# A change to a kernel

A Trainium2 kernel in raw Bass. Each change is traced through the code before it is run; then its result is given, and at the end why.

## The inputs

From the reference program:

~~~python
kernel_name = 'mk_decoder_postln_d1_seqx_r8_ff77a2'
~~~

The reference program's inputs, by name, type and shape:

~~~text
x: float32 [128, 64, 128]
ctx_1024: float32 [128, 64, 128]
L0_attn_W_in: float32 [384, 128]
L0_attn_W_out: float32 [128, 128]
L0_attn_ln_g: float32 [128]
L0_attn_ln_b: float32 [128]
L0_xattn_ln1_g: float32 [128]
L0_xattn_ln1_b: float32 [128]
L0_xattn_ln2_g: float32 [128]
L0_xattn_ln2_b: float32 [128]
L0_xattn_Wq: float32 [128, 1024]
L0_xattn_Wkv: float32 [128, 2048]
L0_xattn_Wo: float32 [1024, 128]
L0_ffn_W1: float32 [8, 128, 512]
L0_ffn_b1: float32 [8, 512]
L0_ffn_W2: float32 [8, 512, 128]
L0_ffn_b2: float32 [8, 128]
L0_ffn_Wg: float32 [128, 8]
L0_ffn_bg: float32 [8]
~~~

## The kernel

This version passes the check below. Parts that the changes do not touch are left out, as marked.

~~~python
import concourse.bass as bass
from concourse import mybir
from contextlib import ExitStack
FFN_ROWS = 256
def ffn_tiles(tokens, experts):
    most = (2 * tokens + experts * (FFN_ROWS - 1)) // FFN_ROWS
    return -(-most // 8) * 8
def decoder_layer(nc, x, ctx_in, w_in, w_out, ln_g, ln_b, ln1_g, ln1_b, ln2_g, ln2_b,
                  w_q, w_kv, w_o, expert_w, w_g, b_g, rot_cos, rot_sin, batch_of, eye,
                  before, expert_ids, region_base, row_ids, tile_ids, x_rows, y_rows, out):
    F32 = mybir.dt.float32
    BF16 = mybir.dt.bfloat16
# ... lines 13 to 17 left out
    B, S, D = x.shape
    P = 128
# ... lines 20 to 22 left out
    HD = 64
    H = w_q.shape[1] // HD
    HH = H // 2
# ... lines 26 to 32 left out
    E = w_g.shape[1]
# ... lines 34 to 36 left out
    T = FFN_ROWS
    TB = T // P
    CAP = N + T
# ... lines 40 to 44 left out
    QS_SCALE = 1.0 / HD ** 0.5
# ... lines 46 to 49 left out
    with ctx:
# ... lines 51 to 54 left out
        def sem(name):
            return ctx.enter_context(nc.semaphore(name))
# ... lines 57 to 69 left out
        score_hi = sb("score_hi", [P, H, D], F32R)
        score_lo = sb("score_lo", [P, H, D], F32R)
        value_w = sb("value_w", [P, H, D])
        win_raw = sb("win_raw", [P, 3, D])
        wout_raw = sb("wout_raw", [P, D])
        wq_raw = sb("wq_raw", [P, H * HD])
        wkv_raw = sb("wkv_raw", [P, 2 * H * HD])
        wo_raw = sb("wo_raw", [P, H // 2, D])
        wqT = sb("wqT", [P, H // 2, D])
        wkT = sb("wkT", [P, H // 2, D])
        wvT = sb("wvT", [P, H // 2, D])
# ... lines 81 to 84 left out
        mv_in = sb("mv_in", [P, 2, 2, 2])
# ... lines 86 to 110 left out
        u_sb = sb("u_sb", [P, 2, 2 * BT, H, S])
        tT = sb("tT", [P, 2, H, P])
# ... lines 113 to 177 left out
        f_x_upper = wq_raw[:].rearrange("p (n t) -> p n t", t=T)[:, 0:2]
        f_w_upper = wkT[:].rearrange("p (q c) d -> p q (c d)", q=2)
        f_xT_hi, f_xT_lo = (w[:].rearrange("p q l s -> p q (l s)") for w in (lT_hi, lT_lo))
        f_w1_hi, f_w1_lo = (w[:].rearrange("p (q h) d -> p q (h d)", q=H // FC)[:, 0:2] for w in (score_hi, score_lo))
        f_h = wkv_raw[:].rearrange("p (q c t) -> p q c t", q=2, t=T)
        f_yb = wqT[:, 0:2 * TB].rearrange("p (q b) d -> p q b d", q=2)
        f_y = wvT[:].rearrange("p (q b) d -> p q b d", q=RING)
# ... lines 185 to 198 left out
        ps_t = pb("ps_t")
        ps_u = pb("ps_u")
        ps_o = pb("ps_o")
# ... lines 202 to 204 left out
        def chain_bank(j):
            return ps_o if j < FILL and j % 2 else ps_a
# ... lines 207 to 220 left out
        F_XT = [ps_o[:, 0:T], ps_a[:, 0:T]]
        F_H = [ps_s, [ps_pT, ps_b]]
        F_Y = [ps_t[:, 0:TB * D], ps_u[:, 0:TB * D]]
        def KVT(j):
            return (ps_pT if 2 <= j < 4 else ps_u)[:, 0:BT * P]
        def U_BANK(n):
            return ps_t if n < 8 and n % 2 else ps_u
        s_norm = sem("s_norm")
        s_rot = sem("s_rot")
        s_lat = sem("s_lat")
        s_gate = sem("s_gate")
        s_place = sem("s_place")
# ... lines 233 to 239 stand in the diff
        prep_ps = sem("prep_ps")
        prep_act = sem("prep_act")
        prep_dve = sem("prep_dve")
        x_in = [sem(f"x_in{q}") for q in range(X_RING)]
        c_in = [sem(f"c_in{q}") for q in range(X_RING)]
        names = """in_stats in_moments in_eps in_rstd x_hat_done c_hat_done xT_ps xnT_done qkv_ps qkv_done sq_done
        qk_eps qk_rstd rot_turned rot_cosed rot_done kvp_done pick_done at_ps yT_done wo_ps
        neg_top_done g_lat_set kv_ps z1_done z1_stats z1_moments z1_eps z1_rstd x1_done l_hat_done
        kv_done kvT_ps kvT_done lT_done u_ps u_done s_ps max_done exp_done inv_done p_done pT_ps pT_done
        t_ps t_done o_ps z2_done z2_stats z2_moments z2_eps z2_rstd x2_done
        x2T_ps x2T_done gate_ps logits_done gexp_done top_done top_at_done den_i_done
        weight_done atf_done picked_done mask_done seen_done rows_kept rids_kept rank_ps pos_all_done pos_sel_done pos_f_done
        pos_done pad_ready cnt_ps tab tab_base tab_ready f_xT_ps f_x_upper_done f_xT_done f_w_upper_done f_w1_hi_done f_w1_lo_done f_h_ps f_h_done f_y_ps f_yb_done f_id_done f_y_done
        e_sum_done e_z_done e_stats e_moments e_eps e_rstd e_nm_done e_out_done""".split()
        (in_stats, in_moments, in_eps, in_rstd, x_hat_done, c_hat_done, xT_ps, xnT_done, qkv_ps, qkv_done, sq_done,
         qk_eps, qk_rstd, rot_turned, rot_cosed, rot_done, kvp_done, pick_done, at_ps, yT_done, wo_ps,
         neg_top_done, g_lat_set, kv_ps, z1_done, z1_stats, z1_moments, z1_eps, z1_rstd, x1_done, l_hat_done,
         kv_done, kvT_ps, kvT_done, lT_done, u_ps, u_done, s_ps, max_done, exp_done, inv_done,
# ... lines 258 to 262 left out
         e_moments, e_eps, e_rstd, e_nm_done, e_out_done) = [sem(n) for n in names]
        s_out = [sem("s_out0"), sem("s_out1")]
        x_routed = [sem("x_routed0"), sem("x_routed1")]
        pad_filled = sem("pad_filled")
        f_in = [sem(f"f_in{q}") for q in range(RING)]
        fw_in = [sem(f"fw_in{q}") for q in range(W_RING)]
        y_routed = [sem(f"y_routed{q}") for q in range(RING)]
        e_in = [sem(f"e_in{q}") for q in range(RING)]
        def count(n):
            return max(n, 0) if isinstance(n, int) else n
# ... lines 273 to 291 left out
            return not isinstance(t, int) or 0 <= t + lag < NT
        def unit_on(t, k):
            return not isinstance(t, int) or 0 <= 4 * t + k < UNITS * NT
        def pair_on(t, p):
            return on(t, 2 - p)
        def one(t):
            return bass.ds(t, 1)
        banks = [ps_s[0], ps_s[1], ps_pT, ps_b, ps_t]
        BANKS = len(banks)
        def turned_jobs(raw, lo, dst):
            return [("t", [raw[:, lo + (4 * g + c) * P:lo + (4 * g + c + 1) * P] for c in range(4)],
                     dst[:, 4 * g:4 * g + 4].rearrange("p c d -> p (c d)")) for g in range(2)]
# ... lines 304 to 314 stand in the diff
            return prep_act, ACT_JOBS.index(at) + 1
        block = ctx.enter_context(nc.Block())
        @block.sync
        def _(sp):
            def load(j):
                q = j % X_RING
                sp.wait_ge(z1_done, count(j - (X_RING - 1)))
                sp.wait_ge(c_hat_done, count(j - (X_RING - 1)))
                sp.dma_start(x_raw[:, q:q + 1, :], x_t[one(j), :, :].rearrange("t p d -> p t d")).then_inc(x_in[q], 16)
# ... lines 324 to 335 stand in the diff
            sp.dma_start(tids[:], tile_ids).then_inc(s_place, 16)
            sp.wait_ge(pad_ready, 2)
            pad_rows = pad_row[:].rearrange("p (o d) -> p o d", o=1).to_broadcast([P, TB, ROW])
            sp.dma_start(x_rows[E * CAP:E * CAP + T, :].rearrange("(b p) d -> p b d", p=P), pad_rows).then_inc(pad_filled, 16)
            load(4)
            load(5)
            def period(t, c):
                if on(t, 6):
                    load(t + 6)
            periods(sp, period)
            sp.wait_ge(tab_ready, 1)
            for e in range(E // 2):
                at = sp.value_load(pad_i[0:1, e:e + 1], min_val=0, max_val=E * CAP - T)
                sp.dma_start(x_rows[bass.ds(at, T), :].rearrange("(b p) d -> p b d", p=P), pad_rows).then_inc(pad_filled, 16)
            AHEAD = 3
            def weights(i, q):
                e = sp.value_load(exw_i[0:1, bass.ds(i, 1)], min_val=0, max_val=E - 1)
                sp.wait_ge(f_y_ps, count(i - (W_RING - 1)))
                settle(sp)
                sp.wait_ge(f_yb_done, count(i - (W_RING - 1)))
                settle(sp)
                sp.dma_start(f_w[q].rearrange("p (o f) -> p o f", o=1),
                             expert_w[bass.ds(e, 1), :, :].rearrange("e p f -> p e f")).then_inc(fw_in[q], 16)
            def ffn(i, q):
                base = sp.value_load(base_i[0:1, bass.ds(i, 1)], min_val=0, max_val=E * CAP)
                sp.wait_ge(f_y_done, count(TB * i - TB * (RING - 1)))
                settle(sp)
                sp.wait_ge(f_id_done, count(i - (RING - 1)))
                settle(sp)
                sp.dma_start(f_x[:, q % RING], x_rows[bass.ds(base, T), :].rearrange("(p b) d -> p b d", p=P)).then_inc(f_in[q % RING], 16)
                if not isinstance(i, int) or i + AHEAD < NF:
                    weights(i + AHEAD, (q + AHEAD) % W_RING)
            sp.wait_ge(tab_ready, 2)
            for i in range(AHEAD):
                weights(i, i)
            for s in x_routed:
                sp.wait_ge(s, 16 * NT)
            sp.wait_ge(pad_filled, 16 * (E + 1))
            rolled_turns(sp, NF, ffn, W_RING, W_RING)
            for s in y_routed:
                sp.wait_ge(s, 16 * TB * (NF // RING))
            def last_in(g, q):
                sp.wait_ge(e_sum_done, count(g - (RING - 1)))
                sp.wait_ge(e_z_done, count(g - (RING - 1)))
                sp.dma_start(e_y[:, q].rearrange("p s c d -> p (s c) d"),
# ... lines 381 to 383 left out
            for q in range(2):
                sp.wait_ge(s_out[q], 16 * (NZ // 2))
        @block.gpsimd
        def _(pool):
# ... lines 388 to 395 left out
            for dst, src in ((g_ctx, ln1_g), (b_ctx, ln1_b), (g_lat, ln2_g), (b_lat, ln2_b)):
                pool.dma_start(dst[:], src.rearrange("(p o) -> p o", o=1)).then_inc(s_lat, 16)
# ... lines 398 to 404 left out
            def scale(t, k):
                n, sl = t * 4 + k, k % 2
                pool.wait_ge(inv_done, n + 1)
                pool.wait_ge(pT_ps, count(n - 1))
# ... lines 409 to 422 left out
            def in_rstds(j):
                q = j % 2
                rstd(mv_in[:, q, :, 1], ve_in[:, q], rs_in[:, q], eps_ln, in_moments, 2 * j + 2, in_eps, in_rstd, j)
# ... lines 426 to 428 left out
            def qk_rstds(j):
                q = j % 2
                rstd(ss_qk[:, q], se_qk[:, q], rs_qk[:, q], eps_l2, sq_done, 2 * j + 2, qk_eps, qk_rstd, j)
            def ctx_hat(j):
                q = j % 2
                pool.wait_ge(in_rstd, j + 1)
                pool.wait_ge(kvT_ps, count(j - 1))
                nc.gpsimd.tensor_scalar(c_hat[:, q], c_raw[:, j % X_RING], mv_in[:, q, 1, 0:1], rs_in[:, q, 1:2],
                                        ALU.subtract, ALU.mult).then_inc(c_hat_done, 1)
# ... lines 438 to 442 left out
            def period(t, c):
                p = c % 2
                for k in range(UNITS):
# ... lines 446 to 449 left out
                    if k == 0 and on(t, 5):
                        in_rstds(t + 5)
                    if k == 0 and on(t, 4):
                        z1_rstds(t + 4)
                    if k == 1 and on(t, 5):
                        ctx_hat(t + 5)
                    if k == 1 and on(t, 4):
                        latent_hat(t + 4)
                    if k == 2 and on(t, 5):
                        qk_rstds(t + 5)
                    if k == 3 and on(t, -4):
                        route(t - 4, p, 0)
                    if k == 1 and on(t, -5):
                        route(t - 5, 1 - p, 1)
            pool.wait_ge(half_set, 7)
            in_rstds(0)
            in_rstds(1)
# ... lines 467 to 484 stand in the diff
            latent_hat(3)
            ctx_hat(4)
            qk_rstds(4)
            periods(pool, period)
            def ffn(i, q):
                pool.wait_ge(f_y_done, TB * (i + 1))
                settle(pool)
                pool.wait_ge(f_id_done, i + 1)
                for b in range(TB):
                    settle(pool)
                    pool.indirect_dma_start(
# ... lines 496 to 498 left out
            def last(g, q):
                if not isinstance(g, int) or g < NZ:
                    pool.wait_ge(e_in[q], (g + (RING - q)) * (16 // RING))
                    pool.wait_ge(e_out_done, count(ZT * g - ZT * (RING - 1)))
# ... lines 503 to 505 left out
                    o = (q - 1) % RING
                    rstd(e_mv[:, o, :, 1], e_ve[:, o], e_rs[:, o], eps_out, e_moments, ZT * g, e_eps, e_rstd, g - 1)
            turns(NZ, last, RING)
            last(NZ, 0)
        @block.scalar
        def _(act):
            act.dma_start(win_raw[:], w_in.rearrange("(c p) d -> p c d", p=P)).then_inc(s_win, 16)
            act.dma_start(wout_raw[:], w_out).then_inc(s_win, 16)
            act.dma_start(gcol[:], ln_g.rearrange("(p o) -> p o", o=1)).then_inc(s_norm, 16)
            act.dma_start(bcol[:], ln_b.rearrange("(p o) -> p o", o=1)).then_inc(s_norm, 16)
            act.dma_start(cosb[:], rot_cos).then_inc(s_rot, 16)
            act.dma_start(sinb[:], rot_sin).then_inc(s_rot, 16)
# ... lines 518 to 524 stand in the diff
                    nc.scalar.activation(woutT[:], bank[:, 3 * D:4 * D], ACT.Copy, scale=0.5).then_inc(prep_act, 1)
                elif kind == "t":
                    nc.scalar.activation(dst, bank[:], ACT.Copy).then_inc(prep_act, 1)
                elif kind == "m":
                    nc.scalar.activation(heads_of(g, score_hi[:]), bank[:].rearrange("p (c d) -> p c d", c=4), ACT.Copy,
                                         scale=QS_SCALE).then_inc(prep_act, 1)
                else:
                    nc.scalar.activation(dst, bank[:].rearrange("p (c d) -> p c d", c=4), ACT.Copy).then_inc(prep_act, 1)
            def x_turned(j):
                act.wait_ge(xT_ps, j + 1)
                nc.scalar.activation(xnT[:, j % 2], A_XT(j), ACT.Identity, scale=gcol[:, 0:1],
                                     bias=bcol[:, 0:1]).then_inc(xnT_done, 1)
            def keep_qkv(j):
                q = j % 2
                act.wait_ge(qkv_ps, j + 1)
                act.wait_ge(sq_done, 2 * j)
                nc.scalar.activation(qkv[:, q], A_QKV(j), ACT.Copy).then_inc(qkv_done, 1)
                for i in range(2):
                    nc.scalar.activation(sq_junk[:, i], A_QKV(j)[:, i * D:(i + 1) * D], ACT.Square,
                                         accum_out=ss_qk[:, q, i:i + 1]).then_inc(sq_done, 1)
            def keep_kvT(j):
                own = j % 4
                act.wait_ge(kvT_ps, j + 1)
                l_part, c_part = (KVT(j)[:, i * P:(i + 1) * P].rearrange("p (b s) -> p b s", b=BT) for i in range(2))
                nc.scalar.activation(kvT[:, own, 0:4:2], l_part, ACT.Identity, scale=g_lat[:, 0:1],
                                     bias=b_lat[:, 0:1]).then_inc(kvT_done, 1)
                nc.scalar.activation(lT_hi[:, own // 2, own % 2], KVT(j)[:, 0:P], ACT.Identity, scale=g_lat[:, 0:1],
                                     bias=b_lat[:, 0:1]).then_inc(kvT_done, 1)
                nc.scalar.activation(kvT[:, own, 1:4:2], c_part, ACT.Identity, scale=g_ctx[:, 0:1],
                                     bias=b_ctx[:, 0:1]).then_inc(kvT_done, 1)
            def keep_rows(j):
                act.wait_ge(kv_ps, j + 1)
                act.wait_ge(t_ps, count(4 * (j - 3)))
                nc.scalar.activation(kv_rows[:, j % KV_RING], KV_BACK.rearrange("p (b d) -> p b d", b=BT),
                                     ACT.Copy).then_inc(kv_done, 1)
            def keep_u(n):
                h, pair = 2 * (n % 8), n // 8 % 2
                act.wait_ge(u_ps, n + 1)
                nc.scalar.activation(u_sb[:, pair, :, h:h + 2, :].rearrange("p n h s -> p h n s"),
                                     U_BANK(n)[:].rearrange("p (h n s) -> p h n s", h=2, s=S), ACT.Copy).then_inc(u_done, 1)
            def exps(t, k):
                n, sl = t * 4 + k, k % 2
                act.wait_ge(max_done, n + 1)
                act.wait_ge(p_done, count(n - 1))
# ... lines 569 to 572 left out
            def keep_t(t, k, p):
# ... lines 574 to 578 left out
                nc.scalar.activation(tT[:, pp, hf * HH:(hf + 1) * HH, b * S:(b + 1) * S],
                                     ps_t[:].rearrange("p (h q) -> p h q", q=S), ACT.Copy).then_inc(t_done, 1)
            def period(t, c):
                p = c % 2
                p3, p2, p1 = (p + 3) % 2, p, (p + 1) % 2
                for k in range(UNITS):
# ... lines 585 to 588 left out
                    if k == 2 and on(t, 5):
                        keep_qkv(t + 5)
                    if pair_on(t, p):
                        keep_u(4 * t + 8 + k)
                    if k == 1 and on(t, -3):
                        act.wait_ge(neg_top_done, t - 2)
                        nc.scalar.activation(gexp[:, p3], top[:, p3, 0:2], ACT.Exp, bias=neg_top[:, p3, 0:1],
                                             accum_out=den[:, p3, 0:1]).then_inc(gexp_done, 1)
                    if k == 3 and on(t, -2):
                        act.wait_ge(x2T_ps, t - 1)
                        nc.scalar.activation(x2T[:, p], B_XT, ACT.Copy).then_inc(x2T_done, 1)
                    if k and unit_on(t, k - 2):
                        keep_t(t, k, p)
                    if k == 1 and on(t, 5):
                        x_turned(t + 5)
                    if k == 3 and on(t, 4):
# ... lines 605 to 643 stand in the diff
            keep_kvT(3)
            periods(act, period)
            act.wait_ge(tab_ready, 1)
            act.wait_ge(pad_ready, 5)
            for e in range(E // 2, E):
                at = act.value_load(pad_i[0:1, e:e + 1], min_val=0, max_val=E * CAP - T)
                act.dma_start(x_rows[bass.ds(at, T), :].rearrange("(b p) d -> p b d", p=P),
                              pad_row[:].rearrange("p (o d) -> p o d", o=1).to_broadcast([P, TB, ROW])).then_inc(pad_filled, 16)
            def upper_weights(i, q):
                act.wait_ge(f_w_upper_done, i + 1)
                nc.scalar.activation(f_w1_hi[:, q % 2], f_w_upper[:, q % 2], ACT.Copy).then_inc(f_w1_hi_done, 1)
            def ffn(i, q):
                act.wait_ge(fw_in[q], (i + (W_RING - q)) * (16 // W_RING))
                for c in range(FC):
                    act.wait_ge(f_h_ps, i * (FC // 2) + (c // 2 + 1))
                    if c == 0:
                        act.wait_ge(f_y_ps, count(i - 1))
# ... lines 661 to 671 left out
                                         bias=e_nm[:, q, c:c + 1]).then_inc(e_out_done, 1)
                act.wait_ge(e_out_done, ZT * g + ZT)
                settle(act)
                act.dma_start(out_z[bass.ds(g * ZT, ZT), :, :].rearrange("t p d -> p t d"),
                              e_out[:, q % 2]).then_inc(s_out[q % 2], 16)
            turns(NZ, last, RING)
        @block.vector
        def _(dve):
            nc.vector.memset(pad_row[:, 0:D + 1], 0.0).then_inc(pad_ready, 1)
            nc.vector.memset(pad_row[:, D + 1:D + 2].bitcast(I32), 2 * N).then_inc(pad_ready, 1)
            nc.vector.memset(ones[:], 1.0).then_inc(pad_ready, 1)
            nc.vector.memset(ones_row[:], 1.0).then_inc(pad_ready, 1)
# ... lines 684 to 690 stand in the diff
                                                   heads_of(g, score_hi[:]).bitcast(F32), ALU.mult, ALU.subtract).then_inc(prep_dve, 1)
                    return
                dve.wait_ge(prep_ps, at + 1)
                if kind == "t":
                    nc.vector.tensor_copy(dst, bank[:]).then_inc(prep_dve, 1)
                else:
                    nc.vector.tensor_copy(dst, bank[:].rearrange("p (c d) -> p c d", c=4)).then_inc(prep_dve, 1)
            def in_sums(j):
                dve.wait_ge(x_in[j % X_RING], 16 * (j // X_RING + 1))
                settle(dve)
                nc.vector.bn_stats(st_in[:, j % 2, 0], x_raw[:, j % X_RING]).then_inc(in_stats, 1)
                dve.wait_ge(c_in[j % X_RING], 16 * (j // X_RING + 1))
# ... lines 703 to 708 left out
            def in_hats(j):
                dve.wait_ge(in_rstd, j + 1)
                nc.vector.tensor_scalar(x_hat[:, j % 2], x_raw[:, j % X_RING], mv_in[:, j % 2, 0, 0:1], rs_in[:, j % 2, 0:1],
                                        ALU.subtract, ALU.mult).then_inc(x_hat_done, 1)
# ... lines 713 to 736 left out
            def scale_queries(j):
                dve.wait_ge(at_ps, j + 1)
                for b in range(BT):
                    nc.vector.tensor_scalar(yT[:, j % 2, b * S:(b + 1) * S], A_QT(j)[:, b * S:(b + 1) * S],
                                            A_AT(j)[:, b:b + 1], None, ALU.mult).then_inc(yT_done, 1)
            def z1_sum(j):
                dve.wait_ge(wo_ps, j + 1)
                dve.wait_ge(qk_rstd, j + 1)
                nc.vector.scalar_tensor_tensor(z1[:, j % 2], A_O(j), rs_qk[:, j % 2, 0:1], x_raw[:, j % X_RING], ALU.mult, ALU.add).then_inc(z1_done, 1)
            def z1_sums(j):
                dve.wait_ge(z1_done, j + 1)
# ... lines 748 to 757 left out
            def split_latents(j):
                c3 = j % 4
                pair, l = c3 // 2, c3 % 2
                dve.wait_ge(kvT_done, 3 * j + 3)
                nc.vector.tensor_tensor(lT_lo[:, pair, l].rearrange("p (b s) -> p b s", s=S), kvT[:, c3, 0:4:2],
                                        lT_hi[:, pair, l].bitcast(F32).rearrange("p (b s) -> p b s", s=S),
                                        ALU.subtract).then_inc(lT_done, 1)
            def period(t, c):
                p = c % 2
                p3, p2, p1 = (p + 3) % 2, p, (p + 1) % 2
                def row_max(k):
                    n, sl = t * 4 + k, k % 2
                    dve.wait_ge(s_ps, n + 1)
                    dve.wait_ge(exp_done, count(n - 1))
# ... lines 772 to 777 left out
                def keep_pT(k):
                    m, ss = t * 4 + (k - 1), (k - 1) % 2
                    dve.wait_ge(pT_ps, m + 1)
                    dve.wait_ge(t_ps, count(m - 1))
                    nc.vector.tensor_copy(pT[:, ss], ps_pT[:]).then_inc(pT_done, 1)
                def z2_sum():
                    dve.wait_ge(o_ps, t - 1)
                    dve.wait_ge(x1_done, t - 1)
                    nc.vector.tensor_tensor(z2[:, p], ps_o[:, 0:D], rows[:, (t - 2) % ROWS_RING], ALU.add).then_inc(z2_done, 1)
# ... lines 787 to 854 left out
                if on(t, 3):
                    split_latents(t + 3)
# ... lines 857 to 868 left out
                    z2_mean()
                if on(t, 0):
                    inverse_sum(0)
                if unit_on(t, -1):
                    keep_pT(0)
                if on(t, -4):
                    route_rows()
                if on(t, 4):
                    z1_sum(t + 4)
                if on(t, -4):
                    seen_add()
                if on(t, 4):
# ... lines 881 to 886 stand in the diff
                    gate_logits()
                if on(t, -2):
                    x2_norm()
                if on(t, -3):
                    gate_top()
                if on(t, 5):
                    in_hats(t + 5)
                if on(t, -3):
                    gate_shift()
                if on(t, 0):
                    inverse_sum(1)
                if unit_on(t, 0):
                    keep_pT(1)
                if on(t, 4):
                    x1_norm(t + 4)
                if on(t, 0):
                    row_max(2)
                if on(t, -3):
                    gate_top_at()
                if on(t, 0):
                    inverse_sum(2)
                if unit_on(t, 1):
# ... lines 909 to 914 stand in the diff
                    gate_inverse()
                if on(t, 5):
                    rot_turn(t + 5)
                if on(t, -3):
                    gate_ids()
                if on(t, 5):
                    rot_cos_part(t + 5)
                if on(t, -3):
                    gate_picked()
                if on(t, 5):
                    rot_add(t + 5)
# ... lines 926 to 929 left out
                if on(t, 5):
                    pick_keys(t + 5)
                    kv_product(t + 5)
                if on(t, -4):
                    place_picked()
                if on(t, -4):
                    place_sum()
                if on(t, -3):
                    gate_mask()
                if on(t, -4):
                    place_int()
                if on(t, 5):
                    scale_queries(t + 5)
            def stats(j):
                in_sums(j)
                in_mean(j, 0)
                in_mean(j, 1)
            def rotate(j):
                rot_turn(j)
                rot_cos_part(j)
                rot_add(j)
            def pick(j):
                pick_keys(j)
                kv_product(j)
            def residual(j):
                z1_sum(j)
                z1_sums(j)
                z1_mean(j)
# ... lines 958 to 1001 stand in the diff
            dve.wait_ge(s_place, 64)
            nc.vector.tensor_copy(tri_bf[:], tri[:]).then_inc(pad_ready, 1)
            rotate(4)
            x1_norm(3)
            pick(4)
            split_latents(2)
            scale_queries(4)
            periods(dve, period)
            steps = [0]
            def then(ins):
                steps[0] += 1
# ... lines 1013 to 1037 left out
            def rowsT(i, q):
                dve.wait_ge(f_xT_ps, i + 1)
                dve.wait_ge(f_h_ps, count(i * (FC // 2) - FC // 2))
# ... lines 1041 to 1045 left out
            def split_weights(i, q):
                dve.wait_ge(fw_in[q], (i + (W_RING - q)) * (16 // W_RING))
                dve.wait_ge(f_w1_hi_done, count(i - 1))
                dve.wait_ge(f_h_ps, count(i * (FC // 2) - FC // 2))
# ... lines 1050 to 1053 left out
            def result(i, q):
                dve.wait_ge(f_y_ps, i + 1)
                dve.wait_ge(f_y_done, count(TB * i - TB))
# ... lines 1057 to 1075 left out
            def last(g, q):
                if not isinstance(g, int) or g < NZ:
                    dve.wait_ge(e_in[q], (g + (RING - q)) * (16 // RING))
                    settle(dve)
                    dve.wait_ge(e_out_done, count(ZT * g - ZT * (RING - 1)))
# ... lines 1081 to 1088 left out
                        dve.wait_ge(e_stats, g * ZT + (n + 1))
                        settle(dve)
                        nc.vector.bn_aggr(e_mv[:, q, c], e_st[:, q, c]).then_inc(e_moments, 1)
                if not isinstance(g, int) or g:
                    o = (q - 1) % RING
                    dve.wait_ge(e_rstd, g)
                    nc.vector.scalar_tensor_tensor(e_nm[:, o], e_mv[:, o, :, 0], -1.0, e_rs[:, o], ALU.mult, ALU.mult).then_inc(e_nm_done, 1)
            turns(NZ, last, RING)
            last(NZ, 0)
        @block.tensor
        def _(pe):
            pe.wait_ge(s_ident, 16)
# ... lines 1101 to 1120 stand in the diff
                        last = nc.tensor.transpose(o, what[c], ident[:])
                        continue
                    h = 8 * (what // 2) + 2 * c + what % 2
                    e = slice((h % 2) * HD, (h % 2 + 1) * HD)
                    if kind == "m":
                        last = nc.tensor.matmul(o, wqT[e, h // 2], wkT[e, h // 2], start=True, stop=True)
                    else:
                        last = nc.tensor.matmul(o, wvT[e, h // 2], wo_raw[e, h // 2], start=True, stop=True)
                last.then_inc(prep_ps, 1)
            def score(t, k, c):
                p = c % 2
                n, sl, b, hf = t * 4 + k, k % 2, k // 2, k % 2
                if k == 0:
                    pe.wait_ge(u_done, 4 * t + (8 - 4 * p))
                    pe.wait_ge(kvT_done, 3 * t + 3)
                pe.wait_ge(exp_done, count(n - 1))
                for j in range(UP):
                    h = hf * HH + 2 * j
                    last = nc.tensor.matmul(ps_s[sl][:, j * P:(j + 1) * P], u_sb[:, c // 2, BT * p + b, h:h + 2].rearrange("p h s -> p (h s)"),
# ... lines 1140 to 1145 stand in the diff
                if k == 2:
                    pe.wait_ge(t_done, 4 * t)
                lo, hi = ((0, 8), (8, 12), (12, 16))[k - 1]
                for h in range(lo, hi):
                    last = nc.tensor.matmul(ps_o[:, 0:D], tT[:, (p + 1) % 2, h], value_w[:, h],
                                            start=(h == 0), stop=(h == H - 1))
                if k == 3:
                    last.then_inc(o_ps, 1)
            def turn_probs(t, k):
                m, ss = t * 4 + (k - 1), (k - 1) % 2
                pe.wait_ge(p_done, m + 1)
                pe.wait_ge(pT_done, m)
# ... lines 1158 to 1160 left out
            def weigh(t, k, p):
# ... lines 1162 to 1166 left out
                nc.tensor.matmul(ps_t[:], kv_rows[:, m // 4 % KV_RING, b], pT[:, ss], start=True, stop=True).then_inc(t_ps, 1)
            def latents_part(n):
                pair = n // 8 % 2
                if n % 4 == 0:
                    tiles = min(n // 4 + 2, NT) if n >= 8 else 2
                    pe.wait_ge(lT_done, tiles)
                    pe.wait_ge(kvT_done, 3 * tiles)
                pe.wait_ge(u_done, n if n >= 8 else count(n - 1))
                l_hi = lT_hi[:, pair].rearrange("p l s -> p (l s)")
                l_lo = lT_lo[:, pair].rearrange("p l s -> p (l s)")
                for j in range(2):
                    h = 2 * (n % 8) + j
                    u = U_BANK(n)[:, j * 2 * P:(j + 1) * 2 * P]
                    nc.tensor.matmul(u, score_hi[:, h], l_hi, start=True, stop=False)
                    nc.tensor.matmul(u, score_hi[:, h], l_lo, start=False, stop=False)
                    last = nc.tensor.matmul(u, score_lo[:, h], l_hi, start=False, stop=True)
                last.then_inc(u_ps, 1)
            def turn_x(j):
                pe.wait_ge(x_hat_done, j + 1)
                pe.wait_ge(z1_done, count(j if j >= FILL else j - 1))
                nc.tensor.transpose(A_XT(j), x_hat[:, j % 2], ident[:]).then_inc(xT_ps, 1)
            def make_qkv(j):
                pe.wait_ge(xnT_done, j + 1)
                nc.tensor.matmul(A_QKV(j), xnT[:, j % 2], winT[:], start=True, stop=True).then_inc(qkv_ps, 1)
            def turn_queries(j):
                pe.wait_ge(kvp_done, j + 1)
                pe.wait_ge(pick_done, j + 1)
                nc.tensor.transpose(A_QT(j), qkv[:, j % 2, 0:D], ident[:])
                nc.tensor.matmul(A_AT(j), kv_prod[:, j % 2], k_pick[:, j % 2], start=True, stop=True).then_inc(at_ps, 1)
            def project(j):
                pe.wait_ge(yT_done, 2 * j + 2)
                nc.tensor.matmul(A_O(j), yT[:, j % 2], woutT[:], start=True, stop=True).then_inc(wo_ps, 1)
            def turn_latents(j):
                pe.wait_ge(l_hat_done, j + 1)
                pe.wait_ge(c_hat_done, j + 1)
                pe.wait_ge(kvT_done, 3 * j)
                nc.tensor.transpose(KVT(j)[:, 0:P], l_hat[:, j % 2], ident[:])
                last = nc.tensor.transpose(KVT(j)[:, P:2 * P], c_hat[:, j % 2], ident[:])
                last.then_inc(kvT_ps, 1)
# ... lines 1206 to 1211 left out
            def period(t, c):
                p = c % 2
                p3, p1 = (p + 3) % 2, (p + 1) % 2
                for k in range(UNITS):
                    if on(t, 0):
                        score(t, k, c)
                    if k == 0:
                        if unit_on(t, -2):
                            weigh(t, 0, p)
                        if pair_on(t, p):
                            latents_part(4 * t + 8)
                    if k == 2 and pair_on(t, p):
                        latents_part(4 * t + 8 + 2)
# ... lines 1225 to 1228 left out
                    if k == 0 and on(t, 4):
                        project(t + 4)
# ... lines 1231 to 1240 left out
                    if k == 3 and on(t, -2):
                        pe.wait_ge(x2_done, t - 1)
                        pe.wait_ge(pos_all_done, count(t - 3))
                        pe.wait_ge(kv_done, min(t + 3, NT))
                        nc.tensor.transpose(B_XT, rows[:, (t - 2) % ROWS_RING], ident[:]).then_inc(x2T_ps, 1)
                    if k == 2 and on(t, 5):
                        make_qkv(t + 5)
                    if k:
                        if k != 2 and pair_on(t, p):
                            latents_part(4 * t + 8 + k)
                        if unit_on(t, k - 2):
                            weigh(t, k, p)
                    if k == 1 and on(t, 5):
                        turn_x(t + 5)
                    if k == 1 and on(t, 2):
                        pe.wait_ge(logits_done, count(t - 2))
                        turn_rows_back(t + 2)
                    if k == 3 and on(t, 4):
                        pe.wait_ge(u_done, 4 * t + 12)
# ... lines 1260 to 1317 stand in the diff
            pe.wait_ge(pos_all_done, NT)
            pe.wait_ge(seen_done, NT + 1)
            nc.tensor.matmul(B_RANK, ones[:], seen[:, NT % 2], start=True, stop=True).then_inc(cnt_ps, 1)
            pe.wait_ge(tab, 1)
            def rowsT(i, q):
                pe.wait_ge(f_in[q % RING], (i + (RING - q % RING)) * (16 // RING))
                pe.wait_ge(f_xT_done, count(2 * i - 2))
                for b in range(TB):
                    last = nc.tensor.transpose(F_XT[q % 2][:, b * P:(b + 1) * P], f_x[:, q % RING, b, 0:D], ident[:])
                last.then_inc(f_xT_ps, 1)
            def hidden(i, q):
                pe.wait_ge(fw_in[q], (i + (W_RING - q)) * (16 // W_RING))
# ... lines 1330 to 1332 left out
                pe.wait_ge(f_h_done, count(i * FC - FC))
# ... lines 1334 to 1341 left out
            def result(i, q):
                pe.wait_ge(f_h_done, i * FC + FC)
                pe.wait_ge(f_yb_done, count(i - 1))
# ... lines 1345 to 1358 left out
_ARGS = {
    "x": "x", "ctx_in": "ctx_1024", "w_in": "L0_attn_W_in", "w_out": "L0_attn_W_out", "ln_g": "L0_attn_ln_g",
    "ln_b": "L0_attn_ln_b", "ln1_g": "L0_xattn_ln1_g", "ln1_b": "L0_xattn_ln1_b", "ln2_g": "L0_xattn_ln2_g",
    "ln2_b": "L0_xattn_ln2_b", "w_q": "L0_xattn_Wq", "w_kv": "L0_xattn_Wkv", "w_o": "L0_xattn_Wo",
# ... lines 1363 to 1419 left out
~~~

## The check

Each version is built for the chip and then run in the instruction-level simulator with its race detector on. The run must end, and the outputs must be finite and agree with the reference within bounds. A version can fail by a data race, a semaphore race, a deadlock, NaN or inf, wrong values, a read of memory that it has not written, or a refusal by the build. The simulator fills memory that was never written with NaN and refuses most reads of bytes that still belong to an earlier tile. The race detector takes semaphore waits and drains, with what follows from them, as order. Queue order serves between TensorE's matmuls and transposes, except in the row-tile case below; on another engine it does not order a compute instruction's write after an earlier compute instruction's read, whatever the distance. It also counts as data races, when nothing orders them, two engines on one PSUM bank and 32-partition quadrant, reads included; two matmuls from different row tiles of one tiling mode into one bank and quadrant; and two Pool instructions in which different Q7 cores both read or both write the same 16 partitions, the cores being counted from each operand's start partition. A wait on an engine's compute instruction covers its earlier compute instructions. Most reads of SBUF or PSUM bytes last written under another tensor's name are refused, padding included.

## Change 1, to the kernel above

~~~diff
--- before.py
+++ after.py
@@ -233,7 +233,8 @@
         s_ident = sem("s_ident")
         s_win = sem("s_win")
         s_wq = sem("s_wq")
-        s_wkv = sem("s_wkv")
+        s_wk = sem("s_wk")
+        s_wv = sem("s_wv")
         s_wo = sem("s_wo")
         half_set = sem("half_set")
         win_kept = sem("win_kept")
@@ -304,11 +305,17 @@
         def heads_of(g, w):
             return w.rearrange("p (c r) d -> p c r d", r=2)[:, 4 * (g // 2):4 * (g // 2) + 4, g % 2]
         jobs = [("in", [win_raw[:, c] for c in range(3)] + [wout_raw[:]], None)]
-        jobs += turned_jobs(wq_raw, 0, wqT) + turned_jobs(wkv_raw, 0, wkT) + turned_jobs(wkv_raw, H * HD, wvT)
-        TURNED = len(jobs)
-        jobs += [("m", g, None) for g in range(4)] + [("v", g, heads_of(g, value_w[:])) for g in range(4)]
-        ACT_JOBS = [0, 2, 4, 6, 7, 8, 9, 10, 11, 13]
-        DVE_JOBS = [1, 3, 5, 7, 8, 9, 10, 12, 14]
+        jobs += turned_jobs(wq_raw, 0, wqT) + turned_jobs(wkv_raw, 0, wkT)
+        jobs += [("m", g, None) for g in range(4)]
+        EARLY = len(jobs)
+        jobs += turned_jobs(wkv_raw, H * HD, wvT)
+        jobs += [("v", g, heads_of(g, value_w[:])) for g in range(4)]
+        ACT_JOBS = [0, 2, 4, 5, 6, 7, 8, 9, 11, 13]
+        DVE_JOBS = [1, 3, 5, 6, 7, 8, 10, 12, 14]
+        def job_bank(at):
+            if at < EARLY:
+                return banks[at % BANKS]
+            return ps_t if at == EARLY + 1 else ps_o
         def prep_kept(at):
             if at in DVE_JOBS:
                 return prep_dve, DVE_JOBS.index(at) + 1
@@ -324,12 +331,13 @@
                 sp.dma_start(c_raw[:, q:q + 1, :], ctx_t[one(j), :, :].rearrange("t p d -> p t d")).then_inc(c_in[q], 16)
             sp.dma_start(ident[:], eye).then_inc(s_ident, 16)
             load(0)
+            load(1)
             sp.dma_start(wq_raw[:], w_q).then_inc(s_wq, 16)
-            load(1)
-            sp.dma_start(wkv_raw[:], w_kv).then_inc(s_wkv, 16)
-            sp.dma_start(wo_raw[:], w_o.rearrange("(c p) n -> p c n", p=P)).then_inc(s_wo, 16)
+            sp.dma_start(wkv_raw[:, 0:H * HD], w_kv[:, 0:H * HD]).then_inc(s_wk, 16)
             load(2)
             load(3)
+            sp.dma_start(wkv_raw[:, H * HD:2 * H * HD], w_kv[:, H * HD:2 * H * HD]).then_inc(s_wv, 16)
+            sp.dma_start(wo_raw[:], w_o.rearrange("(c p) n -> p c n", p=P)).then_inc(s_wo, 16)
             sp.dma_start(tri[:], before).then_inc(s_place, 16)
             sp.dma_start(eids[:], expert_ids).then_inc(s_place, 16)
             sp.dma_start(rbase[:], region_base).then_inc(s_place, 16)
@@ -467,18 +475,18 @@
             ctx_hat(0)
             ctx_hat(1)
             qk_rstds(0)
+            in_rstds(2)
             qk_rstds(1)
-            in_rstds(2)
             z1_rstds(0)
             latent_hat(0)
             z1_rstds(1)
             latent_hat(1)
             in_rstds(3)
+            ctx_hat(2)
             qk_rstds(2)
-            ctx_hat(2)
             ctx_hat(3)
+            qk_rstds(3)
             z1_rstds(2)
-            qk_rstds(3)
             latent_hat(2)
             in_rstds(4)
             z1_rstds(3)
@@ -518,7 +526,7 @@
             act.dma_start(member[:], batch_of).then_inc(s_rot, 16)
             def keep_prepared(at):
                 kind, g, dst = jobs[at]
-                bank = banks[at % BANKS]
+                bank = job_bank(at)
                 act.wait_ge(prep_ps, at + 1)
                 if kind == "in":
                     nc.scalar.activation(winT[:], bank[:, 0:3 * D], ACT.Copy).then_inc(win_kept, 1)
@@ -605,39 +613,38 @@
                         keep_kvT(t + 4)
                     if k == 1 and on(t, 2):
                         keep_rows(t + 2)
+                    if t == 0 and k != 2:
+                        keep_prepared((EARLY, EARLY + 2, None, EARLY + 4)[k])
             keep_prepared(0)
             act.wait_ge(s_norm, 32)
             x_turned(0)
-            keep_prepared(2)
             x_turned(1)
             keep_qkv(0)
+            keep_qkv(1)
+            keep_prepared(2)
             keep_prepared(4)
-            keep_qkv(1)
+            act.wait_ge(s_lat, 64)
+            act.wait_ge(g_lat_set, 1)
+            keep_prepared(5)
+            keep_kvT(0)
             keep_prepared(6)
+            keep_kvT(1)
+            x_turned(2)
             keep_prepared(7)
-            keep_prepared(8)
-            x_turned(2)
-            keep_prepared(9)
             keep_qkv(2)
             x_turned(3)
-            keep_prepared(10)
-            act.wait_ge(s_lat, 64)
-            act.wait_ge(g_lat_set, 1)
-            keep_kvT(0)
-            keep_prepared(11)
+            keep_prepared(8)
             keep_qkv(3)
-            keep_kvT(1)
-            keep_prepared(13)
             keep_u(0)
             keep_rows(0)
             keep_u(1)
+            keep_u(2)
             keep_rows(1)
-            keep_u(2)
-            x_turned(4)
             keep_u(3)
             keep_u(4)
+            x_turned(4)
+            keep_u(5)
             keep_qkv(4)
-            keep_u(5)
             keep_kvT(2)
             keep_u(6)
             keep_u(7)
@@ -684,7 +691,7 @@
             nc.vector.memset(seen[:, 0], 0.0).then_inc(seen_done, 1)
             def keep_prepared(at):
                 kind, g, dst = jobs[at]
-                bank = banks[at % BANKS]
+                bank = job_bank(at)
                 if kind == "m":
                     dve.wait_ge(prep_act, ACT_JOBS.index(at) + 1)
                     nc.vector.scalar_tensor_tensor(heads_of(g, score_lo[:]), bank[:].rearrange("p (c d) -> p c d", c=4), QS_SCALE,
@@ -881,6 +888,8 @@
                     z1_sums(t + 4)
                 if on(t, 4):
                     z1_mean(t + 4)
+                if t < 2:
+                    keep_prepared(EARLY + 5 if t else EARLY + 1)
                 if on(t, 0):
                     row_max(1)
                 if on(t, -3):
@@ -909,6 +918,8 @@
                     keep_pT(2)
                 if on(t, -4):
                     place_all()
+                if t == 0:
+                    keep_prepared(EARLY + 3)
                 if on(t, 0):
                     row_max(3)
                 if on(t, -3):
@@ -958,44 +969,41 @@
             stats(0)
             stats(1)
             in_hats(0)
-            keep_prepared(1)
             in_hats(1)
             dve.wait_ge(s_lat, 64)
             nc.vector.tensor_scalar(g_lat[:], g_lat[:], (1 + EPS_LN) ** -0.5, None, ALU.mult).then_inc(g_lat_set, 1)
-            keep_prepared(3)
             dve.wait_ge(s_rot, 48)
             rotate(0)
-            keep_prepared(5)
+            keep_prepared(1)
+            stats(2)
             pick(0)
             rotate(1)
             scale_queries(0)
-            stats(2)
             pick(1)
             residual(0)
-            keep_prepared(7)
+            keep_prepared(3)
             scale_queries(1)
-            in_hats(2)
             x1_norm(0)
             residual(1)
-            keep_prepared(8)
+            keep_prepared(5)
             stats(3)
+            in_hats(2)
             x1_norm(1)
+            keep_prepared(6)
+            split_latents(0)
             in_hats(3)
             rotate(2)
-            keep_prepared(9)
+            keep_prepared(7)
+            split_latents(1)
             pick(2)
-            keep_prepared(10)
-            split_latents(0)
+            keep_prepared(8)
             rotate(3)
             scale_queries(2)
-            keep_prepared(12)
-            split_latents(1)
-            keep_prepared(14)
+            pick(3)
             residual(2)
-            pick(3)
             stats(4)
+            scale_queries(3)
             x1_norm(2)
-            scale_queries(3)
             in_hats(4)
             residual(3)
             dve.wait_ge(s_gate, 32)
@@ -1101,20 +1109,27 @@
             pe.wait_ge(s_win, 32)
             def prepare(at):
                 kind, what, _ = jobs[at]
-                bank = banks[at % BANKS]
+                bank = job_bank(at)
                 if at == 1:
                     pe.wait_ge(s_wq, 16)
                 if at == 3:
-                    pe.wait_ge(s_wkv, 16)
-                if at == TURNED:
+                    pe.wait_ge(s_wk, 16)
+                if at == 5:
                     for kept in range(1, 5):
                         pe.wait_ge(*prep_kept(kept))
-                if at == TURNED + 4:
-                    pe.wait_ge(*prep_kept(5))
-                    pe.wait_ge(*prep_kept(6))
+                if BANKS <= at < EARLY:
+                    pe.wait_ge(*prep_kept(at - BANKS))
+                if at == EARLY:
+                    pe.wait_ge(s_wv, 16)
+                    pe.wait_ge(z1_done, 4)
+                if at == EARLY + 1:
+                    pe.wait_ge(u_done, 8)
+                if at == EARLY + 2:
                     pe.wait_ge(s_wo, 16)
-                if at >= BANKS:
-                    pe.wait_ge(*prep_kept(at - BANKS))
+                    pe.wait_ge(*prep_kept(EARLY))
+                    pe.wait_ge(*prep_kept(EARLY + 1))
+                if at > EARLY + 2:
+                    pe.wait_ge(*prep_kept(at - 1))
                 for c in range(4):
                     o = bank[:, c * P:(c + 1) * P]
                     if kind in ("in", "t"):
@@ -1140,6 +1155,9 @@
                                             kvT[:, c, 2 * b:2 * b + 2], start=True, stop=True)
                 last.then_inc(s_ps, 1)
             def out_part(t, k, p):
+                if t == 1 and k == 1:
+                    pe.wait_ge(*prep_kept(len(jobs) - 2))
+                    pe.wait_ge(*prep_kept(len(jobs) - 1))
                 if k == 1:
                     pe.wait_ge(t_done, 4 * t - 1)
                     pe.wait_ge(z2_done, t - 1)
@@ -1260,58 +1278,59 @@
                         turn_latents(t + 4)
                     if k == 3 and on(t, 5):
                         turn_queries(t + 5)
+                    if t == 0 and k == 0:
+                        prepare(EARLY)
+                        prepare(EARLY + 1)
+                    if t == 0 and k:
+                        prepare(EARLY + 1 + k)
+                    if t == 1 and k == 0:
+                        prepare(EARLY + 5)
             prepare(0)
             turn_x(0)
-            prepare(1)
+            turn_x(1)
             pe.wait_ge(win_kept, 1)
             make_qkv(0)
+            make_qkv(1)
+            prepare(1)
+            turn_queries(0)
             prepare(2)
-            turn_x(1)
-            prepare(3)
-            make_qkv(1)
-            prepare(4)
-            prepare(5)
-            prepare(6)
-            turn_queries(0)
-            prepare(7)
             turn_queries(1)
             pe.wait_ge(prep_act, 1)
             project(0)
-            prepare(8)
+            prepare(3)
             project(1)
-            prepare(9)
+            prepare(4)
+            prepare(5)
+            turn_latents(0)
+            prepare(6)
+            turn_latents(1)
             turn_x(2)
+            prepare(7)
             make_qkv(2)
             turn_x(3)
-            prepare(10)
-            turn_latents(0)
-            prepare(11)
+            prepare(8)
             make_qkv(3)
-            turn_queries(2)
-            turn_latents(1)
-            prepare(12)
-            prepare(13)
-            project(2)
-            prepare(14)
-            turn_queries(3)
-            for kept in range(TURNED, len(jobs)):
+            for kept in range(5, EARLY):
                 pe.wait_ge(*prep_kept(kept))
             latents_part(0)
             turn_rows_back(0)
             latents_part(1)
-            project(3)
+            turn_queries(2)
             latents_part(2)
             turn_rows_back(1)
+            latents_part(3)
+            project(2)
+            turn_queries(3)
+            latents_part(4)
+            project(3)
             turn_x(4)
-            latents_part(3)
+            latents_part(5)
             make_qkv(4)
-            latents_part(4)
             turn_latents(2)
-            latents_part(5)
             latents_part(6)
+            latents_part(7)
+            turn_latents(3)
             turn_queries(4)
-            turn_latents(3)
-            latents_part(7)
             pe.wait_ge(s_gate, 32)
             pe.wait_ge(pad_ready, 5)
             periods(pe, period)
~~~

### Trace

1. Hunks in order.
   - `s_wkv` splits into `s_wk` and `s_wv`.
   - The job list becomes 0 "in", 1-2 wqT, 3-4 wkT, 5-8 "m", then EARLY = 9: 9-10 wvT, 11-14 "v". `job_bank` is new: `banks` below 9, `ps_t` for 10, `ps_o` for 9 and 11-14.
   - SP loads are reordered and `wkv_raw` arrives in two halves.
   - Pool moves `in_rstds(2)`, `ctx_hat(2)` and `qk_rstds(3)`.
   - The ACT and DVE prologues are reordered. Jobs 9, 11, 13 are kept in ACT period 0; 10 and 12 in DVE period 0; 14 in DVE period 1.
   - PE gets new waits in `prepare` and in `out_part`, periodic `prepare` calls and a reordered prologue.

2. Do the indices match the keep order? ACT keeps 0,2,4,5,6,7,8, then `(EARLY, EARLY + 2, None, EARLY + 4)[k]` gives 9,11,13, equal to ACT_JOBS. DVE keeps 1,3,5,6,7,8, then 10, 12, 14, equal to DVE_JOBS. PE prepares 0..8, then 9 and 10 (t=0,k=0), 11, 12, 13 (k=1,2,3), 14 (t=1,k=0). `prep_ps` at+1 is right throughout.

3. Is `t < 2` legal on a loop value? The existing `min(t + 3, NT)` and `min(n // 4 + 2, NT)` compare period values with integers and choose by the result, so t is an integer here. `periods` itself is left out.

4. Early banks. Jobs 0-4 take ps_s0, ps_s1, ps_pT, ps_b, ps_t; jobs 5-8 take ps_s0, ps_s1, ps_pT, ps_b. Job 5 waits kept 0 to 4 and so has wqT and wkT whole; 6, 7, 8 wait kept 1, 2, 3. "m" jobs alternate row tiles 0 and 64 but each has its own bank. Before `latents_part(0)` PE waits kept 5..8, so score_hi and score_lo are complete, and KVT(2) in ps_pT, rows in ps_b and odd U banks in ps_t find their banks read.

5. Job 9 in ps_o. Chains 1 and 3 used ps_o. `pe.wait_ge(z1_done, 4)` follows `z1_sum(3)`, the last reader, which also waited `qk_rstd` 4, hence the ACT squares. Could chain 5 be in ps_o? It would need FILL above 5, whose line is left out. Then A_O(5), read in period 1, would already meet `out_part` at t=1, k=1, whose shown waits before this change are only `t_done` 3 and `z2_done` 0. That points to FILL of at most 5.

6. Job 10 in ps_t. `u_done` 8 covers keep_u(7), the last reader of a U bank in ps_t. The next writer is `weigh(0,2,p)` (unit 0, k=2). PE ended k=1 with `prepare(11)`, which waits kept 9 and kept 10, so the DVE copy is finished. Closed by `pe.wait_ge(*prep_kept(EARLY + 1))`.

7. Jobs 11-14 all use ps_o with alternating row tiles (g%2). Two row tiles in one bank would race, but `if at > EARLY + 2: pe.wait_ge(*prep_kept(at - 1))` puts the previous matmuls' completion and their reader before each. Operands: 11 reads wvT 0..3, 13 reads wvT 4..7; both are kept before 11; wo_raw is behind `s_wo`.

8. Use of value_w and next write of ps_o: `out_part` at t=1,k=1 waits kept 13 (prep_act 10) and kept 14 (prep_dve 9), covering 11 and 12. The `h` loop is after the wait. Closed.

9. Cycle in period 0? DVE needs only PE k=0 work (project(4), job 10) before its job-10 keep; it stands before `row_max(1)`. PE k=1 needs x_hat 6 from DVE, later than that keep but free of job 11. ACT k=1 keeps 11 after x_turned(5). DVE keep of 12 follows keep_pT(2), needing pT_ps 2 from PE k=2, before `prepare(12)`. PE k=3 needs pick_done 6, after the 12 keep, then waits kept 12 for job 13. ACT keeps 13 at k=3. Job 14 waits kept 13; DVE keeps it in t=1 after wo_ps 6, issued at PE k=0. No cycle.

10. Prologue, first part. PE: turn_x(0), turn_x(1), make_qkv 0 and 1, P1, tq0. DVE rotate(0) needs kq0; K1 needs P1; stats(2) needs load(2), issued after wk and not after any later keep; pick(0) frees tq0; pick(1) frees tq1 after P2. Residual(0) needs project(0) and Pool qk_rstds(0), which precedes in_rstds(2). K3 needs P3 after project(0); scale_queries(1) frees project(1), P4, P5. DVE K5 waits prep_act 4, ACT K5 after `g_lat_set`, incremented long before.

11. Middle and end. ACT keep_kvT(0) needs turn_latents(0), after P5; DVE K6 follows. hats2 and hats3 free turn_x(2) and turn_x(3). K7 and K8 need nothing from later DVE work. PE waits kept 5..8; lp0 needs lT_done 2, given by split_latents(0),(1) before K8. tq2 uses pick(2). lp2 waits u_done 1, lp3 waits 2; project(2) frees residual(2), with Pool ctx_hat(2) needing kvT_ps 1 only. pick(3) precedes residual(2), so tq3 is free. project(3), turn_x(4), lp5 match ACT u4, xt4, u5, kq4. lp7 waits u_done 6; turn_latents(3) waits kvT_done 9 from keep_kvT(2), before u6. All progress.

12. Do the reorderings lose a WAR cover? ss_qk[:,0] is rewritten by keep_qkv(2); turn_x(2) waited z1_done 1, which waited qk_rstd 1. z1[:,0] by residual(2): qk_rstd 3 is behind latent_hat(0) and (1). qkv[:,0] by keep_qkv(4): turn_x(4) waits z1_done 3 or more. rs_in[:,0] by in_rstds(2) follows qk_rstds(0), whose inner eps wait covers ctx_hat(0), if `rstd` waits as its arguments indicate.

13. mv_in[:,0] by stats(2), now ahead of scale_queries(0): the DVE reader in_hats(0) is covered, since rotate(0) depends on qkv 0, which came through x_hat 0. Pool's ctx_hat(0) also reads it. The earlier place, after scale_queries(0), had no printed Pool dependency either; the body of `in_mean` is left out. tq0 writes ps_a while ACT squares may read it; the rotate and pick bodies that would carry `sq_done` are left out, and the old order shows no other cover for tq0. These stay as residual doubt.

14. Split loads: halves 0:H*HD and H*HD:2*H*HD are disjoint; jobs 3 and 4 read the first behind `s_wk`, jobs 9 and 10 the second behind `s_wv`. Legal plain copies.

15. Weighing: no printed line shows a fault. The riskiest new access is the use of ps_o and ps_t inside period 0, closed by `z1_done` 4, `u_done` 8 and kept 10 before `weigh`. Remaining risk lies in stats(2) and hidden bodies. The forecast is a pass.

Verdict before the run: it passes the check (chance of passing: 80 in 100).

### Result

The version failed with a data race.

~~~text
RaceCondition: Single-core race (core 0)
WRITE(mv_in) without proper synchronization with prior op READ(mv_in) which is Pool instruction #23, but this WRITE is only synchronized with Pool instructions through #22.
Prior Instruction I-1447 :  PL TensorScalarPtr wait:S[kvT_ps]>=0 out=[dt.float32@c_hat_set:[[256, 128], [1, 128]]] in=[dt.float32@c_raw_set:[[512, 128], [1, 128]], dt.float32@mv_in_set+2:[[8, 128], [1, 1]], dt.float32@rs_in_set+1:[[4, 128], [1, 1]]] op0=AluOpType.subtract reverse0=False op1=AluOpType.mult reverse1=False apply_transpose=False is_tensor_scalar_addr=False is_scalar_tensor_tensor=False is_tensor_tensor_scan=False negate_second_output=False  update:S[c_hat_done]++1
Current Instruction I-10346 : DVE BNStatsAggregate out=[dt.float32@mv_in_set+2:[[8, 128], [1, 2]]] in=[dt.float32@st_in_set+6:[[24, 128], [1, 6]]]  update:S[in_moments]++1
~~~

## Trying a fix

The write is DVE's `in_mean(2, 1)`: `BNStatsAggregate` from `st_in_set+6` to `mv_in_set+2`, slot 0, context half. The unfinished read is Pool #23, whose inputs `mv_in_set+2` and `rs_in_set+1` and wait `kvT_ps` >= 0 identify `ctx_hat(0)`. DVE knows Pool only through #22, likely the end of `in_rstds(1)`, through `in_hats(1)`. The change set this off by moving `stats(2)` ahead of `pick(0)`, `rotate(1)` and `scale_queries(0)`; one of them likely carried a later Pool wait. Step 13 left this as a doubt. The repair must put `ctx_hat(0)` before the write. A wait for `c_hat_done` 1 does so and keeps the new place. `stats(3)` and `stats(4)` follow `qk_rstd` 1 and 3, which cover `ctx_hat(1)` and `ctx_hat(2)`.

~~~diff
--- before.py
+++ after.py
@@ -976,4 +976,5 @@
             rotate(0)
             keep_prepared(1)
+            dve.wait_ge(c_hat_done, 1)
             stats(2)
             pick(0)
~~~

The wait counts the increment of the very instruction in the message, so the read ends before the write. It cannot deadlock: `ctx_hat(0)` needs only `in_rstd` 1, `kvT_ps` 0 and what precedes it on Pool. The later increment of `ctx_hat(1)` follows the counted one on the same engine. The remaining risk is a second race hidden by the first, in left-out rotate, pick or route bodies, or in the late jobs in `ps_o`; a pass is the likelier outcome. Chance of passing: 77 in 100.

The patched version passed the check.

The run confirms that the added `dve.wait_ge(c_hat_done, 1)` cures the race, with `stats(2)` kept in its new place; the patched version was not run on a chip. The wait stands before all of `stats(2)`, although only `in_mean(2, 1)` needs it, so `in_sums(2)` and `in_mean(2, 0)` are held behind `ctx_hat(0)` too. What covered the old place stays a guess at left-out bodies.

## Why change 1 failed

The deciding rule comes from the check: a write must be ordered after another engine's earlier read, and a wait on an engine's compute instruction covers, of that engine's compute instructions, only those up to it. Before the change the protection likely came from a `qk_rstd` wait in `pick(0)`, since `qk_rstds(0)` follows both `ctx_hat` calls; that body is not printed. The Trainium skill's architecture overview calls unsynchronised access by parallel engines a real hazard. A chip could therefore normalise context tile 0 with tile 2's mean, though Pool has a head start (not run).

The trace in hindsight. Step 13 went wrong. It reached the exact pair, "Pool's ctx_hat(0) also reads it", and then set it aside because "The earlier place, after scale_queries(0), had no printed Pool dependency either". That treated the old and new places as equally safe without listing what the move had crossed.

The printed waits show what remained at the new place: `in_rstd` at 2, whose producer stands one place before `ctx_hat(0)` in Pool's queue. No printed PE or ACT step feeding DVE by then waits on `c_hat_done`. The one printed PE wait on it is in `turn_latents`, first called as `turn_latents(0)`, which comes after `prepare(5)` and so too late to cover `stats(2)`.

Step 15 then said "no printed line shows a fault" and named the `ps_o` and `ps_t` use as riskiest. It listed `stats(2)` only as remaining risk and still forecast a pass, although step 13 held an open pair. Step 10 checked `stats(2)` only for progress, through `load(2)`. The step 12 cover for `rs_in` concerns a Pool write and says nothing about DVE's write of `mv_in`.

To carry over. When a write to a reused slot is moved earlier on its engine, list every reader of the slot's old content, those on the writer's own engine included, and find an order that still holds ahead of the new place, such as a wait on that reader or, for a compute reader, on a later compute instruction of its engine, made directly or through another engine's waits. A wait on the instruction just before the reader does not cover it.
